# A change to a kernel

A Trainium2 kernel in raw Bass for eight cores. Each change is traced through the code before it is run; then its result is given, and at the end why.

## The inputs

From the reference program:

~~~python
kernel_name = 'mk_recurrent_d2_jaxref_1024_1cded3'
~~~

The reference program's inputs, by name, type and shape, before any split over the cores:

~~~text
L0_attn_x: float32 [8, 2048, 1024]
L0_attn_Wq: float32 [16, 64, 1024]
L0_attn_bq: float32 [16, 64]
L0_attn_Wk: float32 [16, 64, 1024]
L0_attn_bk: float32 [16, 64]
L0_attn_Wv: float32 [16, 64, 1024]
L0_attn_bv: float32 [16, 64]
L0_ffn_w_gate: float32 [2816, 1024]
L0_ffn_w_up: float32 [2816, 1024]
L0_ffn_w_down: float32 [1024, 2816]
L1_attn_norm_w: float32 [1024]
L1_attn_A_w: float32 [1024, 1024]
L1_attn_A_b: float32 [1024]
L1_attn_B_w: float32 [1024, 1024]
L1_attn_C_w: float32 [1024, 1024]
L1_attn_D_w: float32 [1024, 1024]
L1_attn_out_w: float32 [1024, 1024]
L1_attn_out_b: float32 [1024]
L1_ffn_norm_weight: float32 [1024]
L1_ffn_gate_w: float32 [8, 1024]
L1_ffn_w1: float32 [8, 2048, 1024]
L1_ffn_b1: float32 [8, 2048]
L1_ffn_w2: float32 [8, 1024, 2048]
L1_ffn_b2: float32 [8, 1024]
~~~

## The kernel

This version passes the check below. Parts that the changes do not touch are left out, as marked.

~~~python
import itertools
import numpy as np
import ml_dtypes
import concourse.bass as bass
import concourse.mybir as mybir
from concourse.bass_types import AP
from concourse.bass_utils import run_bass_kernel_spmd
F32 = mybir.dt.float32
BF16 = mybir.dt.bfloat16
I32 = mybir.dt.int32
I16 = mybir.dt.int16
AF = mybir.ActivationFunctionType
ALU = mybir.AluOpType
AX = mybir.AxisListType
B, S, D = 8, 2048, 1024
NT = S // 128
ND = D // 128
# ... lines 18 to 23 left out
KB = 1024
# ... lines 25 to 54 left out
def run_block(nc, sems, narrative):
    with nc.Block() as block:
        @block.sync
        def _(e):
            narrative(Prog("sync", e, sems))
        @block.gpsimd
        def _(e):
            narrative(Prog("gpsimd", e, sems))
        @block.tensor
        def _(e):
            narrative(Prog("tensor", e, sems))
        @block.vector
        def _(e):
            narrative(Prog("vector", e, sems))
        @block.scalar
        def _(e):
# ... lines 71 to 73 left out
SEM_NAMES = ["sx0", "sx1", "sw0", "sw1", "sw2", "sw3", "gw0", "gw1", "gw2",
             "gw3", "gpd", "sac", "sb2", "ted", "ved", "sed", "std0", "std1",
             "stx0", "stx1", "pod", "scs", "zfs", "lxc", "bvs", "xls", "sls",
             "wdl", "tls", "zls", "zst", "tst", "tris", "obrs"]
SEM_GROUPS = {"rings": 8, "wfs": 4, "ows": 2, "xts": 8, "xrs": 3, "b2s": 2, "oss": 2, "gas": 4,
              "fin": 4, "wqs": 10, "lxs": 5, "lxg": 4, "wls": 3, "wss": 2, "sos": 2, "wgs": 6,
              "x1l": 2, "x1w": 2}
SEM_NAMES += [f"{g}{i}" for g, n in SEM_GROUPS.items() for i in range(n)]
class _NSWrap:
# ... lines 83 to 85 left out
    def alloc_sbuf_tensor(self, name, shape, dtype, **kw):
        return self._nc.alloc_sbuf_tensor(self._pfx + name, shape, dtype, **kw)
# ... lines 88 to 100 left out
def done_by(inst, ctr, n=1):
    inst.then_inc(ctr.h, n)
    return (ctr, ctr.bump(n))
def after(eng, *tokens):
    for t in tokens:
        if t is not None:
            eng.wait_ge(t[0].h, t[1])
def make_consts(nc):
# ... lines 109 to 142 left out
    for n in ("rstd", "c0", "a1", "c1", "a2", "c2", "rq", "m1", "m2", "mx", "wt1", "wt2"):
# ... lines 144 to 150 left out
    const("ps2", [128, NT], I32)
    const("cnt", [128, 1], F32)
    const("cry", [128, 4], F32)
    const("flag", [128, 1], I32)
    return cs, cur[0]
CAP = 640
# ... lines 157 to 163 stand in the diff
    x_h = dram["x1"]
    w_h = dram["wabcd_t"]
    o_h = dram["out"]
    xs_h = dram["xs"]
    os_h = dram["os"]
    w1_h = dram["w1T"]
# ... lines 170 to 174 left out
    mv, bst, rstd, c0, a1, c1, a2, c2, rq = (cs[n] for n in (
        "mv", "bs1", "rstd", "c0", "a1", "c1", "a2", "c2", "rq"))
    nn, sq, rr, lg, pw, mneg = (cs[n] for n in ("nn", "sq", "rr", "lg", "pw", "mneg"))
    m1, m2, mx, wt1, wt2, ps1, ps2, cnt, flag = (cs[n] for n in (
        "m1", "m2", "mx", "wt1", "wt2", "ps1", "ps2", "cnt", "flag"))
    W8 = NT * NE
    def place(name, shape, dtype, off):
        return nc.alloc_sbuf_tensor_at(pfx + name, shape, dtype, offset=off)
    zTa = big
    hTa = big + 32 * KB
    ra = big + 64 * KB
    qa = big + 128 * KB
    assert qa + 64 * KB <= SBUF_END, qa + 64 * KB
    zT = place("zT", [128, NT * D], BF16, zTa)
    hT = place("hT", [128, ND * S], BF16, hTa)
    tall = place("tall", [128, NT * D], BF16, big + 132 * KB)
    ta, oh1, oh2, rk = (place(n, [128, W8], F32, qa + 64 * KB + 512 * i)
                        for i, n in enumerate(("ta", "oh1", "oh2", "rk")))
    msk = place("msk", [128, W8], BF16, qa + 66 * KB)
    obr = place("obr", [1, D], BF16, qa + 62 * KB)
    ring = [place(f"ring{i}", [128, 4096], BF16, ra + 8 * KB * (3, 4, 5, 6, 7, 0, 1, 2)[i])
            for i in range(8)]
    hTe = place("hTe", [128, 16 * CAP], BF16, qa)
    b2b = [place(f"b2b{i}", [128, D], F32, qa + (20 + 4 * i) * KB) for i in range(2)]
    ost = [place(f"ost{i}", [128, D], F32, qa + (28 + 4 * i) * KB) for i in range(2)]
    xTe = [place(f"xTe{i}", [128, ND * CAP], BF16, qa + (46 - 10 * i) * KB)
           for i in range(2)]
    xrow = [place(f"xrow{i}", [128, D], BF16, qa + (56 + 2 * i) * KB) for i in range(3)]
    def gate_set(tag, goff, woff, foff):
        gs = {}
        for k, n in enumerate("abcd"):
            gs[n] = [place(f"g{n}{tag}{i}", [128, 512], F32,
                           goff + (4 * k + 2 * i) * KB) for i in range(2)]
        gs["wb"] = [place(f"wb{tag}{i}", [128, 4 * D], BF16, o) for i, o in enumerate(woff)]
        gs["wf"] = [place(f"wf{tag}{i}", [128, D], F32, o) for i, o in enumerate(foff)]
        return gs
# ... lines 211 to 226 stand in the diff
        return AP(b.tensor, b.offset, [list(b.ap[0]), [1, n], [0, w]])
    def r3(t):
        return t[:].rearrange("p (t e) -> p t e", e=NE)
    def rc3(k):
        b = rcs[:]
        return AP(b.tensor, b.offset + k * NE, [list(b.ap[0]), [0, NT], [1, NE]])
# ... lines 233 to 235 left out
    def start(p, bank, fb_free, bufs, k_nw2, k_id, k_pw):
        V, A, T, G, Y = p.ve, p.se, p.te, p.gp, p.sy
# ... lines 238 to 241 left out
        k_tri = done_by(G.dma_start(out=tri[:], in_=dram["tri"].ap()), p.tris, 16)
# ... lines 243 to 245 left out
        k_gw = done_by(V.tensor_tensor(
            gws[:].rearrange("p (j e) -> p j e", e=NE),
            gwf[:].rearrange("p (j e) -> p j e", e=NE), b3(nw2a, ND, NE),
            ALU.mult), p.ved)
# ... lines 250 to 256 left out
        def norm(t, x_, k_x1, k_x1f):
# ... lines 258 to 265 left out
            V.tensor_scalar(mneg[:, 0:1], mean, -1.0, None, ALU.mult)
            V.tensor_scalar(rr[:, 0:1], var, 1e-5, None, ALU.add)
# ... lines 268 to 270 left out
            V.tensor_tensor(sq[:, 1:2], var, sq[:, 0:1], ALU.mult)
            V.drain()
            V.tensor_scalar(rr[:, 1:2], sq[:, 1:2], 1e-5, None, ALU.add)
            V.tensor_scalar(rr[:, 2:3], sq[:, 1:2], 1e-6, None, ALU.add)
            k = done_by(V.tensor_scalar(rr[:, 3:4], sq[:, 1:2], 1e-5, None, ALU.add), p.ved)
            after(G, k, k_pw)
            k = done_by(G.tensor_tensor(nn[:], rr[:], pw[:], ALU.pow), p.pod)
            yield
            after(A, k)
            def scaled(out, in_, by):
                return A.activation(out, in_, AF.Identity, scale=by)
            A.activation(rstd[:, col], nn[:, 0:1], AF.Identity, scale=1.0)
# ... lines 283 to 285 left out
            k = done_by(scaled(c0[:, col], mneg[:, 0:1], nn[:, 0:1]), p.sed)
            after(A, k)
            scaled(c1[:, col], c0[:, col], nn[:, 1:2])
            k = done_by(scaled(c2[:, col], c0[:, col], nn[:, 2:3]), p.sed)
            after(A, k, k_ztr.get(t - 1))
            k_z = done_by(A.activation(zb[:], x_[:], AF.Identity, bias=c1[:, col],
                                       scale=a1[:, col]), p.sed)
            after(A, k_t.get(t - 1))
            k_x1f[t] = done_by(A.activation(xr[:], x_[:], AF.Identity, bias=c2[:, col],
                                            scale=a2[:, col]), p.sed)
            after(G, k_x1f[t], k_tst.get(t - 1), k_nw2 if t == 0 else None)
            k_t[t] = done_by(G.tensor_tensor(tb[:], xr[:], nw2b[:], ALU.mult), p.pod)
# ... lines 298 to 300 left out
            yield
# ... lines 302 to 313 left out
            yield
# ... lines 315 to 322 left out
            fb_free[b] = k_lg[t] = done_by(V.tensor_scalar(
                lg[:, t * NE:(t + 1) * NE], pq[b][:, 0:NE], rq[:, col], None, ALU.mult),
                p.ved)
            yield
        ab_tok = {}
# ... lines 328 to 331 left out
        def load_abcd(nk, w, gs, *room):
            i = wf_n.get(id(gs), 0)
            wf_n[id(gs)] = i + 1
            sl = i % len(gs["wf"])
            after(Y, wf_free.get((id(gs), sl)), *room)
            k_wf[nk, w] = sl, done_by(Y.dma_start(out=gs["wf"][sl][:], in_=w_h.ap()[nk, w]),
                                      p.wfs[sl], 16)
        def cast_abcd(nk, w, gs, *room):
            wb = gs["wb"][nk % len(gs["wb"])]
            sl, k = k_wf[nk, w]
            after(V, k, ab_free.get(nk - len(gs["wb"])), *room)
            wf_free[id(gs), sl] = ab_tok[nk, w] = done_by(V.tensor_tensor(
                wb[:, w * D:(w + 1) * D].rearrange("p (j n) -> p j n", j=ND),
                gs["wf"][sl][:].rearrange("p (j n) -> p j n", j=ND), b3(nwa, ND, 128),
                ALU.mult), p.ved)
        k_bank = {}
# ... lines 348 to 353 stand in the diff
            after(Y, k_zst[4 * c + 3], k_zst[4 * c + 2], *room)
# ... lines 355 to 366 stand in the diff
                    inst = T.matmul(bank[:], wb[:, w * D + j * 128: w * D + (j + 1) * 128],
                                    strided_ap(zT, ch * 4 * D + j * 128,
# ... lines 369 to 386 stand in the diff
                    else:
                        inst = A.activation(g_[:], bank[:], AF.Sigmoid)
# ... lines 389 to 395 stand in the diff
                    V.drain()
                    if nk < K0:
                        V.tensor_copy(cry[:, nk:nk + 1], carry[nk])
# ... lines 399 to 408 stand in the diff
        def load_piece():
            k = piece_next[0]
            if k >= 8 * NE:
                return
            piece_next[0] += 1
            e, i = k // 8, k % 8
            if k >= 8:
                after(G, piece_free[k - 8])
# ... lines 417 to 425 left out
                    [:, 4 * q:4 * q + 4, :]
            piece_tok[k] = done_by(G.dma_start(out=d_, in_=s_), sem, 16)
        l1 = L1()
        l1.norm = norm
        l1.k_bank = k_bank
        l1.load_z = load_z
# ... lines 432 to 439 stand in the diff
            after(Y, k_dn, k_lg[last], k_t[last], k_zst[last], k_zst[last - 1],
                  k_xst[last], k_xst[last - 1])
            for c in range(4):
                after(Y, k_tst[4 * c + 3])
                k_tl[c] = done_by(Y.dma_start(
                    out=tall[:, c * 4 * D:(c + 1) * 4 * D].rearrange("p (t d) -> p t d", t=4),
                    in_=dram["trow"].ap()[c * 512:(c + 1) * 512, :]
                    .rearrange("(t p) d -> p t d", p=128)), p.xts[4 + c], 16)
            after(G, k_dn)
            k_cast = done_by(G.dma_start(out=obr[:], in_=dram["outb_row"].ap()), p.obrs, 16)
            def top(src, one, best):
# ... lines 451 to 454 left out
                V.tensor_tensor(r3(rk), r3(rk), rc3(0), ALU.mult)
# ... lines 456 to 460 left out
            after(V, k_lg[last])
            top(lg, oh1, m1)
            V.scalar_tensor_tensor(ta[:], oh1[:], -1e30, lg[:], ALU.mult, ALU.add)
            V.drain()
            top(ta, oh2, m2)
            k_m = done_by(V.tensor_tensor(msk[:], oh1[:], oh2[:], ALU.add), p.ved)
# ... lines 467 to 475 stand in the diff
                                start=False, stop=(s == NT - 1))
            done_by(inst, p.ted)
            ctp = pq[6]
            for tc in range(NT):
                inst = T.matmul(ctp[:, 0:NE], ones[:], msk[:, tc * NE:(tc + 1) * NE],
                                start=(tc == 0), stop=(tc == NT - 1))
            k_rk = done_by(inst, p.ted)
            after(V, k_rk)
            V.tensor_scalar(ta[:], rkp[:, 0:W8], float(CAP), 1e6, ALU.is_ge, ALU.mult)
            V.tensor_tensor(r3(rk), rkp[:, 0:W8].rearrange("p (t e) -> p t e", e=NE),
                            rc3(1), ALU.add)
            V.tensor_reduce(cnt[:], ctp[:, 0:NE], axis=AX.X, op=ALU.max)
            V.drain()
            V.tensor_tensor(rk[:], rk[:], ta[:], ALU.add)
            V.tensor_scalar(flag[:], cnt[:], float(CAP), None, ALU.is_gt)
            V.drain()
            V.tensor_tensor(oh1[:], oh1[:], rk[:], ALU.mult)
            V.tensor_tensor(oh2[:], oh2[:], rk[:], ALU.mult)
            V.drain()
            V.tensor_reduce(m1[:], r3(oh1), axis=AX.X, op=ALU.add)
            V.tensor_reduce(m2[:], r3(oh2), axis=AX.X, op=ALU.add)
            V.drain()
            V.tensor_copy(ps1[:], m1[:])
            k_pos = done_by(V.tensor_copy(ps2[:], m2[:]), p.ved)
            last_slot = G.to_reg(SLOTS - 1)
            after(G, k_pos, k_fill)
            for tc in range(NT):
                after(G, k_tl[tc // 4])
                for ps in (ps1, ps2):
                    k_sc = done_by(G.indirect_dma_start(
# ... lines 506 to 513 stand in the diff
            V.tensor_scalar(wt1[:], wt2[:], 1.0, None, ALU.add)
            V.drain()
# ... lines 516 to 522 stand in the diff
            n_row = [0]
            blocks = [(e, blk) for e in range(NE) for blk in range(NBLK)]
            k_row = {}
            def load_rows():
                k = n_row[0]
                if k == len(blocks):
# ... lines 529 to 549 stand in the diff
            k_b2 = {}
            b2_free = {}
            def load_b2(e):
                after(Y, b2_free.get(e - 2), k_sc if e < 2 else None)
                k_b2[e] = done_by(Y.dma_start(
                    out=b2b[e % 2][:],
                    in_=b2_h.ap()[:, e * D:(e + 1) * D].partition_broadcast(128)),
# ... lines 557 to 566 stand in the diff
            k_mm2 = {}
            k_o = {}
            ost_n = [0]
            for e in range(NE):
                load_b2(e)
                if e == NE - 1:
                    k_room = xrow_free[(NE * NBLK - 1) % 3]
                    for w in (3, 1, 0, 2):
                        load_abcd(K0, w, g2nd, k_room)
                    for w in (3, 1, 0, 2):
                        cast_abcd(K0, w, g2nd, k_room)
                after(T, k_xT[e])
                for hc in range(16):
# ... lines 580 to 582 left out
                    after(T, k_bank.get(b), k_bank.get(b + 1))
# ... lines 584 to 591 left out
                    k_mm = done_by(inst, p.ted)
                    if hc % 4 == 3:
                        piece_free[e * 8 + hc // 4] = k_mm
                        load_piece()
                    after(A, k_mm, k_sc if e == 0 and hc == 0 else None)
                    k_bank[b] = k_bank[b + 1] = k_h[e] = done_by(A.activation(
                        hTe[:, hc * CAP:(hc + 1) * CAP].rearrange("p (n c) -> p n c", n=2),
                        two_banks(b), AF.Gelu, bias=b1s[:, e * 16 + hc: e * 16 + hc + 1]),
# ... lines 600 to 603 left out
                for blk in range(NBLK):
                    o_ = ost[ost_n[0] % 2]
                    k_o_free = k_o.get(ost_n[0] - 2)
                    for half in range(2):
                        b = 4 + (blk % 2) * 2 + half
                        after(T, k_mm2.get(b))
                        for hc in range(16):
                            inst = T.matmul(
                                pq[b][:],
                                hTe[:, hc * CAP + blk * 128: hc * CAP + (blk + 1) * 128],
                                ring[4 + hc // 4][:, (hc % 4) * D + half * 512:
                                                  (hc % 4) * D + (half + 1) * 512],
                                start=(hc == 0), stop=(hc == 15))
                        k_mm = done_by(inst, p.ted)
                        after(V, k_mm, k_b2[e])
                        if half == 0:
                            after(V, k_o_free, k_sc if e == 0 and blk == 0 else None)
                        k_mm2[b] = done_by(V.tensor_tensor(
                            o_[:, half * 512:(half + 1) * 512], pq[b][:],
                            b2b[e % 2][:, half * 512:(half + 1) * 512], ALU.add), p.ved)
                    s0 = e * CAP + blk * 128
                    after(Y, k_mm2[b])
# ... lines 626 to 628 left out
                    if e + 1 < NE:
                        turn_rows(e + 1, blk)
                        load_rows()
                b2_free[e] = k_mm2[b]
                for q in range(4):
                    piece_free[e * 8 + 4 + q] = k_mm
                for q in range(4):
                    load_piece()
# ... lines 637 to 687 stand in the diff
                k_ow[i] = done_by(G.dma_start(
# ... lines 689 to 700 stand in the diff
                if nk == ND - 2:
                    load_ow(0, ab_free[nk])
                    load_ow(1, ab_tok[ND - 1, 2])
            k_ab = ab_free[ND - 1]
            k_ps = {}
# ... lines 706 to 712 stand in the diff
                    k_x2[tc] = done_by(Y.dma_start(
                        out=xt2[tc % 4][:], in_=x_h.ap()[tc * 128:(tc + 1) * 128, :]),
                        p.xts[tc % 4], 16)
            for tc in range(3):
                load_x(tc)
# ... lines 718 to 730 stand in the diff
                        inst = T.matmul(pq[b][:], hT[:, j * S + tc * 128: j * S + (tc + 1) * 128],
                                        owT[j // 4][:, (j % 4) * D + half * 512: (j % 4) * D + (half + 1) * 512],
                                        start=False, stop=(j == ND - 1))
                    k_y = done_by(inst, p.ted)
                    after(V, k_y, k_n)
                    o_ = ot[r][:, half * 512:(half + 1) * 512]
                    k_ps[b] = done_by(V.tensor_tensor(o_, pq[b][:], o_, ALU.add), p.ved)
                V.drain()
                after(V, k_gy[tc])
                k_m = done_by(V.tensor_tensor(ot[r][:], ot[r][:], gy[:, tc * D:(tc + 1) * D],
                                              ALU.mult), p.ved)
                after(G, k_m, k_x2[tc])
                k_x2f[tc] = done_by(G.tensor_tensor(ot[r][:], ot[r][:], xt2[r][:], ALU.add),
                                    p.pod)
                after(Y, k_x2f[tc])
                k_st[tc] = done_by(Y.dma_start(out=o_h.ap()[tc * 128:(tc + 1) * 128, :],
                                               in_=ot[r][:]), p.fin[r], 16)
            after(Y, *(k_st[NT - 4 + i] for i in range(4)))
            return flag
        l1.rest = rest
# ... lines 751 to 753 left out
def make_l0(nc, dram, pq, psum, cs, big, make_l1_, pfx="a_"):
    x_h = dram["x"]
# ... lines 756 to 759 left out
    def place(name, shape, dtype, off):
        return nc.alloc_sbuf_tensor_at(pfx + name, shape, dtype, offset=off)
# ... lines 762 to 765 left out
    w_at = big
# ... lines 767 to 808 left out
    def narrative(p):
        V, A, T, G, Y = p.ve, p.se, p.te, p.gp, p.sy
        for t, h in ((ident, "ident"), (negm, "negm")):
            k_id = done_by(G.dma_start(out=t[:], in_=dram[h].ap()), p.gpd, 16)
# ... lines 813 to 817 left out
        for i, (n, g, col, w) in enumerate(pieces):
            k_w[n, g] = done_by(G.dma_start(
# ... lines 820 to 822 left out
            if (n, g) == ("v", 0):
                k_bv = done_by(G.dma_start(
# ... lines 825 to 830 left out
        def load_x(i):
# ... lines 832 to 834 left out
            k_ld[i] = done_by(Y.dma_start(out=(xf + [xt2])[n][:],
                                          in_=x_h.ap()[i * 128:(i + 1) * 128, :]), p.lxs[n], 16)
# ... lines 837 to 847 left out
        def bn(i):
# ... lines 849 to 856 left out
            k = done_by(V.tensor_scalar(ve0[:, i:i + 1], mv0[:, 2 * i + 1:2 * i + 2], 1e-5,
                                        None, ALU.add), p.ved)
            after(G, k, k_pw)
            k = done_by(G.tensor_tensor(rs0[:, i:i + 1], ve0[:, i:i + 1], pw[:, 0:1],
                                        ALU.pow), p.pod)
            yield
            after(V, k)
            k_st[i] = done_by(V.scalar_tensor_tensor(
                nm0[:, i:i + 1], mv0[:, 2 * i:2 * i + 1], -1.0, rs0[:, i:i + 1],
                ALU.mult, ALU.mult), p.ved)
# ... lines 867 to 882 left out
        def norm_tile(i):
            buf = (xf + [xt2])[x_buf(i)]
            after(A, k_ld[i], k_st[i], k_tr.get(i - 2))
            k_xf[i] = done_by(A.activation(xnb[i % 2][:], buf[:], AF.Identity,
                                           bias=nm0[:, i:i + 1], scale=rs0[:, i:i + 1]),
                              p.sed)
        def turn_tile(i):
# ... lines 890 to 892 left out
            assert c < 2 or all(tag in done for tag, _ in chunk_tasks(c - 2))
            after(T, k_xf[i], k_id if i == 0 else None)
            for j in range(ND):
                inst = T.transpose(bk[:, j * 128:(j + 1) * 128],
                                   xnb[i % 2][:, j * 128:(j + 1) * 128], ident[:])
                if j == 3:
                    yield
# ... lines 900 to 904 left out
            yield
        def qk_group(which, c, hp):
# ... lines 907 to 910 left out
            for j in range(ND):
# ... lines 912 to 915 left out
                if j % 2 == 1 and j < ND - 1:
                    yield
# ... lines 918 to 920 left out
            if which == "q":
                after(A, qk_last.get(c - 2))
                fb_free[b] = k_q[c, hp] = done_by(A.activation(
                    dst[:, hp * 512:(hp + 1) * 512], pq[b], AF.Identity,
                    bias=bqs[:, hp:hp + 1], scale=0.125), p.sed)
            else:
                fb_free[b] = k_k[c, hp] = done_by(A.activation(
                    dst[:, hp * S + c * 512: hp * S + (c + 1) * 512], pq[b], AF.Identity,
                    bias=bks[:, hp:hp + 1], scale=1.0), p.sed)
            yield
# ... lines 931 to 980 left out
        k_row = {}
# ... lines 982 to 1028 left out
        def x_norm(t):
            after(A, k_ld[t])
            k_xf[t] = done_by(A.activation(qb[2][:, 0:D], qb[2][:, 0:D], AF.Identity,
                                           bias=nm0[:, t:t + 1], scale=rs0[:, t:t + 1]), p.sed)
# ... lines 1033 to 1042 left out
        def load_unit(u):
            if u < len(units):
                src, w, _ = units[u]
# ... lines 1046 to 1049 left out
        def turn_unit(u, k):
            _, w, dst = units[u]
# ... lines 1052 to 1071 left out
        def quant_units():
            load_unit(0)
            load_unit(1)
            k_m = {}
# ... lines 1076 to 1123 left out
        gs = [bn(i) for i in range(4)]
# ... lines 1125 to 1315 left out
        l1 = new_l1(p, bank, fb_free, dict(zb=zb, zTt=zTt, tb=tb, xr=xr, nw2b=nw2b), k_nw2, k_id, k_pw)
# ... lines 1317 to 1320 left out
        k_hT = {}
        k_dn = {}
# ... lines 1323 to 1328 left out
        k_gs = {}
        k_xst = {}
        k_sbf = {}
        def x_turn(t):
# ... lines 1333 to 1340 left out
            fb_free[b] = k_xqT[t] = done_by(A.activation(xqT[t % 2][:], bk, AF.Identity,
                                                         scale=1.0), p.sed)
        def gate_up(t, s):
# ... lines 1344 to 1348 left out
            for half in range(2):
                after(T, k_h.get((half, s % 2)))
                for j in range(ND):
                    inst = T.matmul(pq[b + half][:, 0:w], xqT[t % 2][:, j * 128:(j + 1) * 128],
                                    strided_ap(wg, (2 * i0 + half) * D + j * 128,
# ... lines 1354 to 1356 left out
                if half == 0:
# ... lines 1358 to 1364 left out
            k_h[1, s % 2] = k_g[hf] = done_by(V.tensor_tensor(d_, pq[b + 1][:, 0:w], d_,
                                                              ALU.mult), p.ved)
        def h_turn(t, hf):
# ... lines 1368 to 1370 left out
            for c0, n in ((11 * hf, 8), (11 * hf + 8, 3)):
                b = bank()
                bk = pq[b].bitcast(BF16)
                for c in range(n):
                    o0 = (c0 + c - 11 * hf) * 128
# ... lines 1376 to 1378 left out
                after(A, k, k_dn.get(t - 1))
                fb_free[b] = k_hT[t] = done_by(A.activation(
                    hqT[:, c0 * 128:(c0 + n) * 128], bk[:, 0:n * 128], AF.Identity, scale=1.0),
                    p.sed)
        def tail_loads(t):
# ... lines 1384 to 1388 left out
            after(Y, k_x1f.get(t - 2), k_xst.get(t - 2))
            k_x1l[t] = done_by(Y.dma_start(out=x1t[t % 2][:],
                                           in_=x_h.ap()[t * 128:(t + 1) * 128, :]),
                               p.x1l[t % 2], 16)
        def down(t, half):
            after(T, k_hT[t], k_wd if t == 0 else None, k_gs.get(t - 1))
            for c in range(NI):
                inst = T.matmul(pq[4 + half], hqT[:, c * 128:(c + 1) * 128],
                                strided_ap(wd, half * 4 * FFN_I + c * 128,
                                           [[FFN_I, 4], [1, 128]]),
                                start=(c == 0), stop=(c == NI - 1))
            k_dn[t] = done_by(inst, p.ted)
        def gate_silu(t):
            after(A, k_dn[t], k_sg.get(t - 1))
            k_gs[t] = done_by(A.activation(gb[:], psum[:, 2048:3072], AF.Silu), p.sed)
        def residual(t):
            after(V, k_gs[t], k_sl[t])
            k_sbf[t] = k = done_by(V.tensor_tensor(gb[:], gb[:], sb[:], ALU.mult), p.ved)
            after(G, k, k_x1l[t])
            k_sg[t] = k_x1[t] = done_by(G.tensor_tensor(x1t[t % 2][:], x1t[t % 2][:], gb[:],
                                                        ALU.add), p.pod)
        def x1_store(t):
            after(Y, k_x1[t])
            k_xst[t] = done_by(Y.dma_start(out=x1_h.ap()[t * 128:(t + 1) * 128, :],
                                           in_=x1t[t % 2][:]), p.x1w[t % 2], 16)
        k_zero = done_by(G.memset(zt[:], 0.0), p.pod)
# ... lines 1415 to 1428 left out
        k_fill = None
        for t in range(NT):
            prev, more, done_, last_ = t > 0, t + 1 < NT, t > 1, t == NT - 1
            nrm = l1.norm(t - 2, x1t[t % 2], k_x1, k_x1f) if done_ else iter(())
            if done_:
                gate_silu(t - 2)
# ... lines 1435 to 1468 left out
            k_fill = zero_piece(t - 2) or k_fill
            next(nrm, None)
# ... lines 1471 to 1477 left out
            next(nrm, None)
# ... lines 1479 to 1487 left out
            next(nrm, None)
# ... lines 1489 to 1491 left out
            next(nrm, None)
            k_c[1] = quant_c(k, 1, HW)
        l1.k_bank.update({0: k_h[0, 0], 1: k_h[1, 0], 2: k_h[0, 1], 3: k_h[1, 1]})
        t = NT - 1
        gate_silu(t - 1)
# ... lines 1497 to 1505 left out
        l1.group(0, 0)
        nrm = l1.norm(t - 1, x1t[(t - 1) % 2], k_x1, k_x1f)
        next(nrm)
# ... lines 1509 to 1514 left out
        next(nrm)
        next(nrm)
        down(t, 1)
        next(nrm)
        gate_silu(t)
        residual(t)
        after(G, k_dn[t])
        for i in range(3):
            l1.load_piece()
        x1_store(t)
        l1.cast_w(1, 0)
        l1.cast_w(1, 2)
        l1.load_w(2, 3)
        l1.load_w(2, 1)
# ... lines 1529 to 1545 stand in the diff
    p.ve.bn_stats(stt[:, 6:12], xtile[:, 512:1024])
    p.ve.drain()
    p.ve.bn_aggr(stt[:, 12:14], stt[:, 0:12])
    p.ve.drain()
    p.ve.tensor_scalar(stt[:, 14:15], stt[:, 13:14], eps, None, ALU.add) \
        .then_inc(p.ved.h, 1)
# ... lines 1552 to 1558 left out
    p.ve.scalar_tensor_tensor(stt[:, 12:13], stt[:, 12:13], -1.0,
                              stt[:, 15:16], ALU.mult, ALU.mult) \
# ... lines 1561 to 1563 left out
    inst = p.se.activation(xn_out, xtile, AF.Identity,
                           bias=stt[:, 12:13], scale=stt[:, 15:16])
    if out2 is not None:
        inst = p.se.activation(out2, xtile, AF.Identity,
                               bias=stt[:, 12:13], scale=stt[:, 15:16])
    return inst
def make_l1_attn(nc, dram, pq, pfx="c_"):
    x_h = dram["x1"]
# ... lines 1572 to 1587 left out
    owT = nc.alloc_sbuf_tensor("owT", [128, ND * D], BF16)
# ... lines 1589 to 1592 left out
    obr = nc.alloc_sbuf_tensor("obr", [1, D], BF16)
# ... lines 1594 to 1603 left out
    def narrative(p):
# ... lines 1605 to 1612 left out
        for j in range(ND):
            p.gp.dma_start(out=owT[:, j * D:(j + 1) * D],
# ... lines 1615 to 1623 left out
        for (dst, row) in ((nwb, nwr), (obb, obr)):
            for vh in range(2):
# ... lines 1626 to 1633 left out
                p.se.activation(dst[:, vh * 512:(vh + 1) * 512], bank[:],
                                AF.Identity, scale=1.0).then_inc(p.sed.h, 1)
                se_bc.append(p.sed.bump())
# ... lines 1637 to 1644 left out
        for i in range(NT):
# ... lines 1646 to 1649 left out
            p.sy.dma_start(out=xt[sl][:], in_=x_h.ap()[i * 128:(i + 1) * 128, :]) \
# ... lines 1651 to 1657 left out
            se_xn.append(p.sed.bump())
# ... lines 1659 to 1667 left out
            p.ve.tensor_scalar(stt[:, 1:2], stt[:, 0:1], 1.0 / D, 1e-5,
                               ALU.mult, ALU.add).then_inc(p.ved.h, 1)
# ... lines 1670 to 1680 left out
            p.ve.tensor_tensor(tmp[:], xn1t[sl][:], nwb[:], ALU.mult) \
# ... lines 1682 to 1684 left out
            p.se.activation(xn2b[sl][:], tmp[:], AF.Identity,
                            scale=stt[:, 2:3]).then_inc(p.sed.h, 1)
# ... lines 1687 to 1689 left out
            ve_x2.append(p.ved.v)
# ... lines 1691 to 1699 left out
            te_tr.append(p.ted.bump())
# ... lines 1701 to 1704 left out
            ve_evac.append(p.ved.bump())
# ... lines 1706 to 1712 left out
        for nk in range(ND):
# ... lines 1714 to 1726 left out
            for w in range(4):
                for ch in range(4):
                    bank = pq[(w * 4 + ch) % 2]
                    if not (nk == 0 and w == 0 and ch < 2):
                        p.te.wait_ge(p.sed.h, se_ev[(w * 4 + ch - 2) % 100]
                                     if False else se_gprev2)
                    for j in range(ND):
                        inst = p.te.matmul(
                            bank[:],
                            wsl[sl][:, (w * ND + j) * 128:(w * ND + j + 1) * 128],
                            xn2T[:, j * S + ch * 512: j * S + (ch + 1) * 512],
# ... lines 1738 to 1741 left out
                    if w == 0:
                        p.se.wait_ge(p.ved.h, ve_dbprev) if ve_dbprev else None
                        p.se.activation(ga[:, ch * 512:(ch + 1) * 512], bank[:],
                                        AF.Sigmoid, bias=ab_sb[:, nk:nk + 1]) \
                            .then_inc(p.sed.h, 1)
                    elif w == 1:
                        p.se.activation(gb_[:, ch * 512:(ch + 1) * 512], bank[:],
                                        AF.Identity, scale=1.0).then_inc(p.sed.h, 1)
                    elif w == 2:
                        p.se.activation(gc[:, ch * 512:(ch + 1) * 512], bank[:],
                                        AF.Sigmoid).then_inc(p.sed.h, 1)
                    else:
                        p.se.activation(gd[:, ch * 512:(ch + 1) * 512], bank[:],
                                        AF.Sigmoid).then_inc(p.sed.h, 1)
# ... lines 1756 to 1765 left out
            p.ve.tensor_tensor(hT[:, nk * S:(nk + 1) * S], gc[:], hs_[:],
                               ALU.mult).then_inc(p.ved.h, 1)
# ... lines 1768 to 1771 left out
        for tc in range(NT):
            sl = tc % 2
            b0 = pq[2 + (tc % 2) * 2]
# ... lines 1775 to 1821 left out
def make_l1_ffn(nc, dram, pq, pfx="d_"):
    x_h = dram["x1"]
# ... lines 1824 to 1860 left out
    def narrative(p):
# ... lines 1862 to 1880 left out
        for vh in range(2):
# ... lines 1882 to 1887 left out
            p.se.activation(nwb[:, vh * 512:(vh + 1) * 512], bank[:],
                            AF.Identity, scale=1.0).then_inc(p.sed.h, 1)
# ... lines 1890 to 1895 left out
        for i in range(NT):
# ... lines 1897 to 1912 left out
            p.ve.tensor_scalar(stt[:, 1:2], stt[:, 0:1], 1.0 / D, 1e-6,
                               ALU.mult, ALU.add).then_inc(p.ved.h, 1)
# ... lines 1915 to 1929 left out
            p.se.activation(tb[sl][:], tmp[:], AF.Identity,
                            scale=stt[:, 2:3]).then_inc(p.sed.h, 1)
# ... lines 1932 to 1951 left out
        for tc in range(NT):
# ... lines 1953 to 1964 left out
            p.se.activation(gl[:, tc * NE:(tc + 1) * NE], bank[:, 0:NE],
                            AF.Identity, scale=1.0).then_inc(p.sed.h, 1)
# ... lines 1967 to 1969 left out
        for tc in range(NT):
# ... lines 1971 to 1996 left out
            p.ve.tensor_scalar(c8, c8, gsc[:, 12:13], None, ALU.mult) \
# ... lines 1998 to 2006 left out
        for e in range(NE):
# ... lines 2008 to 2014 left out
            for q in range(4):
# ... lines 2016 to 2025 left out
                w1qv.append((sq, sq.bump(16)))
# ... lines 2027 to 2035 left out
            for vh in range(2):
# ... lines 2037 to 2041 left out
                p.se.activation(b2b[:, vh * 512:(vh + 1) * 512], bank[:],
                                AF.Identity, scale=1.0).then_inc(p.sed.h, 1)
                se_b2prev = p.sed.bump()
            for hf in range(4):
# ... lines 2046 to 2048 left out
                for hc in range(NHC2):
# ... lines 2050 to 2067 left out
                    p.se.activation(
                        hTh[:, hc * 512:(hc + 1) * 512],
                        bank[:], AF.Gelu, bias=b1s[:, e * 16 + hc: e * 16 + hc + 1]) \
# ... lines 2071 to 2076 left out
                for tr in range(4):
                    tc = hf * 4 + tr
                    for dh in range(2):
# ... lines 2080 to 2100 left out
                        p.ve.scalar_tensor_tensor(a_sl, bank[:], ce, a_sl,
                                                  ALU.mult, ALU.add)
                        p.ve.drain()
                        p.ve.scalar_tensor_tensor(
                            a_sl, b2b[:, dh * 512:(dh + 1) * 512], ce, a_sl,
                            ALU.mult, ALU.add).then_inc(p.ved.h, 1)
# ... lines 2107 to 2116 left out
        for tc in range(NT):
# ... lines 2118 to 2123 left out
            p.sy.dma_start(out=xt[sl][:], in_=x_h.ap()[tc * 128:(tc + 1) * 128, :]) \
# ... lines 2125 to 2144 left out
            p.ve.tensor_tensor(otb[sl][:], s1b[sl][:], tdst, ALU.mult)
            p.ve.drain()
            p.ve.tensor_tensor(otb[sl][:], xt[sl][:], otb[sl][:], ALU.add) \
# ... lines 2148 to 2173 left out
def build_fused():
# ... lines 2175 to 2186 left out
    base = nc.sbuf_base
    narrC = make_l1_attn(nc, dram, pq)
    nc.sbuf_base = base
    narrD = make_l1_ffn(nc, dram, pq)
    nc.sbuf_base = base
    cs, big = make_consts(nc)
# ... lines 2193 to 2200 stand in the diff
            phase_barrier(p)
            narrD(p)
    run_block(nc, sems, narrative)
    return nc
def _prep_inputs(inputs):
    x = np.ascontiguousarray(np.asarray(inputs["L0_attn_x"], dtype=np.float32))
# ... lines 2207 to 2278 left out
~~~

## The check

Each version is built for the chip and then run in the instruction-level simulator with its race detector on. The run must end, and the outputs must be finite and agree with the reference within bounds. A version can fail by a data race, a semaphore race, a deadlock, NaN or inf, wrong values, a read of memory that it has not written, or a refusal by the build. The simulator fills memory that was never written with NaN and refuses most reads of bytes that still belong to an earlier tile.

## Change 1, to the kernel above

~~~diff
--- before.py
+++ after.py
@@ -157,7 +157,7 @@
 NBLK = CAP // 128
 SLOTS = NE * CAP
 HALF = CAP // 2
-K0 = 3
+K0 = 4
 class L1:
     pass
 def make_l1(nc, dram, pq, cs, big, spare, pfx="e_"):
@@ -211,16 +211,18 @@
     cry = cs["cry"]
     fin = qa + 68352
     assert fin + 8 * KB <= SBUF_END
-    g1st = gate_set("p", hTa + 12 * KB, [big + (60 + 8 * i) * KB for i in range(K0)],
+    g1st = gate_set("p", hTa + 12 * KB, [big + (60 + 8 * i) * KB for i in range(3)],
                     (spare, hTa + 8 * KB, big + 84 * KB))
-    g2nd = gate_set("q", qa, (qa + 36 * KB, qa + 46 * KB),
+    g2nd = gate_set("q", qa, (qa + 46 * KB, qa + 36 * KB),
                     (qa + 54 * KB, qa + 58 * KB, fin, fin + 4 * KB))
+    ga3 = [place(f"ga3{i}", [128, 512], F32, fin + 2 * i * KB) for i in range(2)]
+    sg = place("sg", [128, D], F32, qa + 32 * KB)
     gy = place("gy", [128, NT * D], F32, ra)
     gb0 = [place(f"gb0{i}", [128, D], F32, qa + (16 + 8 * i) * KB) for i in range(2)]
     gb1 = [place(f"gb1{i}", [128, D], F32, qa + (20 + 8 * i) * KB) for i in range(2)]
     xt2 = [place(f"xt2{i}", [128, D], F32, zTa + i * 4 * KB) for i in range(4)]
     ot = [place(f"ot{i}", [128, D], F32, zTa + (16 + i * 4) * KB) for i in range(4)]
-    owT = [place(f"owT{i}", [128, ND * D // 2], BF16, qa + (36 + 18 * i) * KB)
+    owT = [place(f"owT{i}", [128, ND * D // 2], BF16, qa + (46 + 8 * i) * KB)
            for i in range(2)]
     def b3(t, n, w):
         b = t[:]
@@ -348,6 +350,7 @@
         k_g = {n: {} for n in "abcd"}
         n_ch = [0]
         k_hT = {}
+        k_hs = {}
         k_zl = {}
         carry = {}
         def load_z(c, *room):
@@ -355,12 +358,13 @@
             k_zl[c] = done_by(Y.dma_start(out=zT[:, c * 4 * D:(c + 1) * 4 * D],
                                           in_=dram["z_img"].ap()[:, c * 4 * D:(c + 1) * 4 * D]),
                               p.xts[c], 16)
-        def group(nk, ch, gs):
+        def group(nk, ch, gs, *room):
             wb = gs["wb"][nk % len(gs["wb"])]
             r = n_ch[0] % 2
             n_ch[0] += 1
+            b0 = 4 * r if nk >= K0 else 0
             for n, w in (("d", 3), ("b", 1), ("a", 0), ("c", 2)):
-                b = "dbac".index(n)
+                b = b0 + "dbac".index(n)
                 bank = pq[b]
                 after(T, k_bank.get(b), ab_tok[nk, w], k_zl[ch])
                 for j in range(ND):
@@ -369,18 +373,19 @@
                                                [[D, 4], [1, 128]]),
                                     start=(j == 0), stop=(j == ND - 1))
                 k_mm = done_by(inst, p.ted)
-                g_ = gs[n][r]
+                g_ = ga3[r] if (n, nk) == ("a", 3) else gs[n][r]
                 if n == "b":
                     after(V, k_mm, k_g["d"][r])
                     k_bank[b] = k_g["b"][r] = done_by(V.tensor_tensor(
                         g_[:], bank[:], gs["d"][r][:], ALU.mult), p.ved)
                     V.drain()
+                    yield
                     continue
                 if n == "d":
                     after(A, k_mm, k_g["b"].get(r))
                     inst = A.activation(g_[:], bank[:], AF.Sigmoid)
                 else:
-                    after(A, k_mm, k_hT.get(r))
+                    after(A, k_mm, k_hT.get(r), *room)
                     if n == "a":
                         inst = A.activation(g_[:], bank[:], AF.Sigmoid,
                                             bias=abs_[:, nk:nk + 1])
@@ -389,7 +394,7 @@
                 k_bank[b] = k_g[n][r] = done_by(inst, p.sed)
                 if n == "a":
                     after(V, k_g["a"][r])
-                    V.tensor_tensor_scan(gs["b"][r][:], gs["a"][r][:], gs["b"][r][:],
+                    V.tensor_tensor_scan(gs["b"][r][:], g_[:], gs["b"][r][:],
                                          zcol[:] if ch == 0 else carry[nk],
                                          ALU.mult, ALU.add)
                     carry[nk] = gs["b"][r][:, 511:512]
@@ -399,10 +404,14 @@
                         carry[nk] = cry[:, nk:nk + 1]
                 elif n == "c":
                     after(V, k_g["c"][r])
-                    k_hT[r] = done_by(V.tensor_tensor(
+                    k_hT[r] = k_hs[nk, ch] = done_by(V.tensor_tensor(
                         hT[:, nk * S + ch * 512: nk * S + (ch + 1) * 512],
                         gs["c"][r][:], gs["b"][r][:], ALU.mult), p.ved)
+                yield
             ab_free[nk] = k_mm
+        def whole(*a):
+            for _ in group(*a):
+                pass
         piece_tok = {}
         piece_free = {}
         piece_next = [0]
@@ -432,8 +441,9 @@
         l1.load_piece = load_piece
         l1.load_w = lambda nk, w, *room: load_abcd(nk, w, g1st, *room)
         l1.cast_w = lambda nk, w, *room: cast_abcd(nk, w, g1st, *room)
-        l1.group = lambda nk, ch: group(nk, ch, g1st)
-        def rest(k_dn, k_xst, k_fill):
+        l1.group = lambda nk, ch: whole(nk, ch, g1st)
+        l1.parts = lambda nk, ch: group(nk, ch, g1st)
+        def rest(k_dn, k_gs, k_xst, k_fill):
             last = NT - 1
             load_z(3)
             k_tl = {}
@@ -467,9 +477,11 @@
             k_wt = done_by(V.tensor_tensor(wt2[:], m2[:], m1[:], ALU.subtract), p.ved)
             for w in (0, 2):
                 cast_abcd(2, w, g1st)
-            group(1, 0, g1st)
+            for w in (3, 1, 0):
+                load_abcd(3, w, g1st)
+            whole(1, 1, g1st)
             rkp = pq[7]
-            after(T, k_m, k_tri)
+            after(T, k_m, k_tri, k_gs)
             T.matmul(rkp[:, 0:W8], tri[:], msk[:], start=True, stop=False)
             for s in range(1, NT):
                 inst = T.matmul(rkp[:, s * NE:W8], ones[:], msk[:, 0:W8 - s * NE],
@@ -506,8 +518,15 @@
                         out=xs_h.ap(), out_offset=bass.IndirectOffsetOnAxis(ps[:, tc:tc + 1], 0),
                         in_=tall[:, tc * D:(tc + 1) * D], in_offset=None,
                         bounds_check=last_slot, oob_is_err=False), p.scs, 16)
-            for nk, ch in ((1, 1), (1, 2), (0, 3), (1, 3), (2, 0), (2, 1), (2, 2), (2, 3)):
-                group(nk, ch, g1st)
+            for nk, ch in ((1, 2), (0, 3), (1, 3)):
+                whole(nk, ch, g1st)
+            for w in (3, 1):
+                cast_abcd(3, w, g1st)
+            load_abcd(3, 2, g1st)
+            whole(2, 0, g1st)
+            for w in (0, 2):
+                cast_abcd(3, w, g1st)
+            whole(2, 1, g1st)
             after(A, k_wt)
             k_ex = done_by(A.activation(wt2[:], wt2[:], AF.Exp), p.sed)
             after(V, k_ex)
@@ -516,7 +535,6 @@
             V.reciprocal(wt1[:], wt1[:])
             V.drain()
             V.tensor_tensor(wt2[:], wt2[:], wt1[:], ALU.mult)
-            k_first = k_hT[(n_ch[0] - 1) % 2]
             xrow_free = {}
             k_xT = {}
             bank_tr = {}
@@ -529,21 +547,21 @@
                     return
                 n_row[0] += 1
                 e, blk = blocks[k]
-                after(Y, xrow_free.get(k % 3), k_sc if k < 3 else None)
+                after(Y, xrow_free.get(k % 3), *((k_sc, ab_tok[3, 2]) if k < 3 else ()))
                 s0 = e * CAP + blk * 128
                 k_row[k] = done_by(Y.dma_start(
                     out=xrow[k % 3][:], in_=xs_h.ap()[s0:s0 + 128, :]), p.xrs[k % 3], 16)
             def turn_rows(e, blk):
                 k = e * NBLK + blk
                 row = xrow[k % 3]
-                b = blk % 4
+                b = blk % 4 + (4 if e == 0 else 0)
                 bank = pq[b][:].bitcast(BF16)
-                after(T, k_row[k], k_bank.get(b))
+                after(T, k_row[k], k_bank.get(b), k_pos if k == 0 else None)
                 for j in range(ND):
                     inst = T.transpose(bank[:, j * 128:(j + 1) * 128],
                                        row[:, j * 128:(j + 1) * 128], ident[:])
                 k_tt = xrow_free[k % 3] = done_by(inst, p.ted)
-                after(A, k_tt, k_first if k == 0 else None)
+                after(A, k_tt, ab_tok[3, 2] if k == 0 else None)
                 k_bank[b] = k_xT[e] = done_by(A.activation(
                     strided_ap(xTe[e % 2], blk * 128, [[CAP, ND], [1, 128]]),
                     bank.rearrange("p (j c) -> p j c", j=ND), AF.Identity, scale=1.0), p.sed)
@@ -557,10 +575,26 @@
                     p.b2s[e % 2], 16)
             for blk in range(3):
                 load_rows()
-            for blk in range(NBLK):
-                turn_rows(0, blk)
-                load_rows()
-            after(G, k_first)
+            for nk, ch in ((2, 2), (2, 3), (3, 0), (3, 1)):
+                whole(nk, ch, g1st, k_dn, k_fill)
+            whole(3, 2, g1st)
+            turn_rows(0, 0)
+            load_rows()
+            turn_rows(0, 1)
+            load_rows()
+            last_g = group(3, 3, g1st)
+            next(last_g)
+            next(last_g)
+            turn_rows(0, 2)
+            load_rows()
+            next(last_g)
+            turn_rows(0, 3)
+            load_rows()
+            for _ in last_g:
+                pass
+            turn_rows(0, 4)
+            load_rows()
+            after(G, k_hs[3, 3])
             for i in range(3):
                 load_piece()
             k_h = {}
@@ -637,51 +671,63 @@
             k_moe = k_mm
             k_oall = [k_o[ost_n[0] - 2], k_o[ost_n[0] - 1]]
             k_gy = {}
-            gb_free = {}
             k_xg = {}
+            k_xn = {}
+            k_in = {}
+            k_mix = {}
+            def load_gate_x(tc):
+                if tc < NT:
+                    after(Y, k_moe if tc == 0 else None, k_xn.get(tc - 8))
+                    k_xg[tc] = done_by(Y.dma_start(
+                        out=gy[:, tc * D:(tc + 1) * D],
+                        in_=x_h.ap()[tc * 128:(tc + 1) * 128, :]), p.xts[tc % 8], 16)
             def gather_pair(tc):
+                if tc >= NT:
+                    return
                 r = tc % 2
-                after(Y, k_moe if tc == 0 else None)
-                k_xg[tc] = done_by(Y.dma_start(
-                    out=gy[:, tc * D:(tc + 1) * D], in_=x_h.ap()[tc * 128:(tc + 1) * 128, :]),
-                    p.xts[tc % 8], 16)
                 after(G, *(k_oall if tc == 0 else ()))
-                after(G, gb_free.get(tc - 2))
-                ks = []
+                after(G, k_mix.get(tc - 2))
+                k_in[tc] = []
                 for n, (ps, buf) in enumerate(((ps1, gb0), (ps2, gb1))):
-                    ks.append(done_by(G.indirect_dma_start(
+                    k_in[tc].append(done_by(G.indirect_dma_start(
                         out=buf[r][:], out_offset=None, in_=os_h.ap(),
                         in_offset=bass.IndirectOffsetOnAxis(ps[:, tc:tc + 1], 0),
                         bounds_check=last_slot, oob_is_err=False), p.gas[2 * r + n], 16))
-                return ks
-            def gate_tile(tc, ks):
+            def gate_norm(tc):
+                g_ = gy[:, tc * D:(tc + 1) * D]
+                after(A, k_xg[tc])
+                k_xn[tc] = done_by(A.activation(g_, g_, AF.Identity, bias=c0[:, tc:tc + 1],
+                                                scale=rstd[:, tc:tc + 1]), p.sed)
+            def gate_mix(tc):
                 r = tc % 2
                 g_ = gy[:, tc * D:(tc + 1) * D]
-                after(A, k_xg[tc])
-                k = done_by(A.activation(g_, g_, AF.Identity, bias=c0[:, tc:tc + 1],
-                                         scale=rstd[:, tc:tc + 1]), p.sed)
-                after(V, k, *ks)
+                after(V, k_xn[tc], *k_in[tc])
                 V.scalar_tensor_tensor(g_, gb0[r][:], wt1[:, tc:tc + 1], g_,
                                        ALU.mult, ALU.add)
                 V.drain()
-                k = done_by(V.scalar_tensor_tensor(g_, gb1[r][:], wt2[:, tc:tc + 1], g_,
-                                                   ALU.mult, ALU.add), p.ved)
-                after(A, k)
-                k = done_by(A.activation(gb1[r][:], g_, AF.Sigmoid), p.sed)
+                k_mix[tc] = done_by(V.scalar_tensor_tensor(
+                    g_, gb1[r][:], wt2[:, tc:tc + 1], g_, ALU.mult, ALU.add), p.ved)
+            def gate_silu(tc):
+                g_ = gy[:, tc * D:(tc + 1) * D]
+                after(A, k_mix[tc], k_gy.get(tc - 1))
+                k = done_by(A.activation(sg[:], g_, AF.Sigmoid), p.sed)
                 after(G, k)
-                k_gy[tc] = gb_free[tc] = done_by(G.tensor_tensor(g_, g_, gb1[r][:], ALU.mult),
-                                                 p.pod)
-            k_pair = {}
+                k_gy[tc] = done_by(G.tensor_tensor(g_, g_, sg[:], ALU.mult), p.pod)
             for tc in range(2):
-                k_pair[tc] = gather_pair(tc)
+                load_gate_x(tc)
+                gather_pair(tc)
             seen = [0]
             def gate_step():
+                tc = seen[0]
                 seen[0] += 1
-                tc = seen[0] - 3
-                if 0 <= tc < NT:
-                    gate_tile(tc, k_pair[tc])
-                    if tc + 2 < NT:
-                        k_pair[tc + 2] = gather_pair(tc + 2)
+                load_gate_x(tc + 2)
+                if 0 <= tc - 3 < NT:
+                    gate_silu(tc - 3)
+                if 0 <= tc - 2 < NT:
+                    gate_mix(tc - 2)
+                    gather_pair(tc)
+                if tc < NT:
+                    gate_norm(tc)
             k_ow = {}
             def load_ow(i, k):
                 after(G, k)
@@ -689,12 +735,13 @@
                     out=owT[i][:].rearrange("p (j n) -> p j n", j=4),
                     in_=dram["outwT"].ap()[i * 512:(i + 1) * 512, :]
                     .rearrange("(j p) n -> p j n", p=128)), p.ows[i], 16)
+            k_bank.update(k_mm2)
             for nk in range(K0, ND):
                 order_ = (3, 1, 0, 2) if nk + 1 < ND else ()
                 for w in order_:
                     load_abcd(nk + 1, w, g2nd)
                 for ch in range(4):
-                    group(nk, ch, g2nd)
+                    whole(nk, ch, g2nd)
                     if order_:
                         cast_abcd(nk + 1, order_[ch], g2nd)
                     gate_step()
@@ -706,7 +753,7 @@
             k_x2 = {}
             k_x2f = {}
             k_st = {}
-            after(T, k_ow[0], k_ow[1], k_hT[0], k_hT[1], k_cast)
+            after(T, k_ow[0], k_ow[1], k_cast)
             def load_x(tc):
                 if tc < NT:
                     after(Y, k_ab if tc == 0 else None, k_x2f.get(tc - 4))
@@ -718,13 +765,17 @@
             for tc in range(NT):
                 r = tc % 4
                 load_x(tc + 3)
+                if tc < 3:
+                    gate_step()
+                if tc % 4 == 0:
+                    after(T, k_hs[ND - 1, tc // 4])
                 after(A, k_x2[tc], k_st.get(tc - 4), k_ab if tc == 0 else None)
                 k_n = done_by(A.activation(ot[r][:], xt2[r][:], AF.Identity,
                                            bias=c0[:, tc:tc + 1], scale=rstd[:, tc:tc + 1]),
                               p.sed)
                 for half in range(2):
-                    b = 4 + (tc % 2) * 2 + half
-                    after(T, k_ps.get(b), k_mm2.get(b))
+                    b = (tc % 2) * 2 + half
+                    after(T, k_ps.get(b), k_bank.get(b))
                     T.matmul(pq[b][:], ones[0:1, :], obr[:, half * 512:(half + 1) * 512],
                              start=True, stop=False)
                     for j in range(ND):
@@ -1529,17 +1580,28 @@
         l1.group(0, 1)
         nrm = l1.norm(t, x1t[t % 2], k_x1, k_x1f)
         next(nrm)
+        g = l1.parts(0, 2)
+        next(g)
+        next(g)
+        next(nrm)
+        next(g)
+        next(g)
+        next(g, None)
         l1.cast_w(2, 3)
         l1.cast_w(2, 1)
         l1.load_w(2, 0)
         l1.load_w(2, 2)
-        l1.group(0, 2)
+        g = l1.parts(1, 0)
+        next(g)
+        next(g)
         next(nrm)
-        next(nrm)
+        next(g)
+        next(g)
+        next(g, None)
         next(nrm)
         for i in range(2):
             l1.load_piece()
-        return l1, k_dn[NT - 1], k_xst, k_fill
+        return l1, k_dn[NT - 1], k_gs[NT - 1], k_xst, k_fill
     return narrative
 def _emit_layernorm(p, xn_out, xtile, stt, eps=1e-5, out2=None):
     p.ve.bn_stats(stt[:, 0:6], xtile[:, 0:512])
@@ -2193,8 +2255,8 @@
     layer0 = make_l0(nc, dram, pq, psum, cs, big,
                      lambda spare: make_l1(nc, dram, pq, cs, big, spare))
     def narrative(p):
-        l1, k_dn, k_xst, k_fill = layer0(p)
-        over = l1.rest(k_dn, k_xst, k_fill)
+        l1, k_dn, k_gs, k_xst, k_fill = layer0(p)
+        over = l1.rest(k_dn, k_gs, k_xst, k_fill)
         with p.eng.If(p.eng.value_load(over[0:1, 0:1])):
             phase_barrier(p)
             narrC(p)
~~~

### Trace

1. Hunks in diff order.
- `K0` goes from 3 to 4.
- `g1st` keeps three `wb`. `g2nd` swaps its two `wb`. New: `ga3` at `fin`, `sg` at qa+32K. `owT` moves to qa+46K and qa+54K.
- `k_hs` is added. `group` becomes a generator with `room` and with `b0 = 4 * r` for late nk. `a` of nk 3 goes to `ga3`. `whole` drains the generator.
- `rest` takes `k_gs`. nk 3 loads and casts use `wfs`. `load_rows` and `turn_rows` get new waits, and expert 0 turns in banks 4-7.
- The gate path is split into load, gather, norm, mix and silu. `k_bank.update(k_mm2)` is added.
- The final projection uses banks 0-3, waits per chunk on `k_hs`, and runs three more `gate_step` calls.
- The layer-0 tail interleaves `parts(0, 2)` and `parts(1, 0)` with `nrm`. `k_gs` is returned.

2. Does the generator run to its end? The yields are after d, after b (before `continue`), after a and after c, so four. `next` four times plus `next(g, None)` reaches `ab_free[nk] = k_mm`. For `last_g`: two, one, then the `for`. `nrm` had 1+3 calls and now has 1+1+1+1, matching the four yields in `norm`. Counts agree.

3. Are all groups present? Tail: (0,0), (0,1), (0,2), (1,0). Rest: (1,1), (1,2), (0,3), (1,3), (2,0), (2,1), (2,2), (2,3), (3,0) to (3,3). That is 16, with ch ascending within each nk, so `carry` is right. `cry` is [128, 4], so column 3 exists. n_ch is 16 when nk 4 starts, so r is 0.

4. Does hT of nk 3 overwrite live gates? hT row nk is 4 KiB, so nk 3 is hTa+12K..16K, exactly `gap0` and `gap1`. Their last reader is the scan of (2,3) on V. The first overwrite is V's multiply in (3,0), later on V's FIFO and behind a drain. nk 3 writes its own a into `ga3`, and the scan now reads `g_`. b, c and d lie at hTa+16K..28K, under nk 4 to 6, written only with `g2nd`. Reuse of `ga3[r]` waits `k_hT.get(r)`. Closed.

5. Who else owns `fin`..fin+4K? `msk` ends at qa+66K+256 = 67840, below 68352. `g2nd` wf slot 2 is loaded in expert 7, behind `k_room`. The older layer-0 tenants are in lines left out. A's write waits for `k_dn` and `k_fill`. It also follows `ab_tok[3, 0]`, whose load sits on Y behind `k_lg[last], k_t[last], k_zst[last]` and `k_xst[last]`. That ordering is broad.

6. wf slots for nk 3: loads 12, 13, 14, 15 take slots 0, 1, 2, 0. Slot 1 is hTa+8K..12K, which is hT of nk 2. (3,1) is cast on V before `whole(2, 0)`, the first writer there, so this holds. Slot 2 waits for cast (2,2), traced just before. Load (3,2) comes after cast (3,3) in the code, so `wf_free` has the right token. wb for nk 3 is 3 % 3 = 0; the cast waits `ab_free[0]`, and `whole(0, 3)` precedes it. Good.

7. Slot 0 is `spare`, whose address is in lines left out. It is now alive until `ab_tok[3, 2]`. The first xrow loads and the first xTe write wait on that token. `tall` (qa+4K..36K) and `obr` have no such wait; whether `spare` meets them cannot be read.

8. Pieces: 3+2 early ones fill rings 0-4, big+88K..128K. Rings 5-7 are big+64K..88K, over the wb slots and wf slot 2. `after(G, k_hs[3, 3])` follows the last matmul of nk 3, and V's casts are older. Covered.

9. PSUM in expert 0's turns. Banks 4 and 5 were last read by Silu; T waits `k_gs` before the rank matmuls. Banks 6 and 7 held `ctp` and `rkp`; V's reads end before `k_pos`, which T awaits at k == 0. Block 4 returns to bank 4 and waits `k_bank[4]`. The expert's second matmuls ask only for `k_mm2.get(b)`, empty at first. Could A still be reading bank 4? No: T waits `k_xT[0]`, A's newest evacuation, and ScalarE is strict FIFO.

10. A cycle? Y's row loads wait for `k_sc` and `ab_tok[3, 2]`. G's scatters wait for V's `k_pos` and Y's earlier `tall` loads. V's cast (3,2) waits on a Y load issued before the rows. No edge comes back. `xrow_free` is set by each turn before the matching load, 3+5 loads as before.

11. Second phase banks. r=0 uses 0-3, last held by Gelu reads recorded in `k_bank`; r=1 uses 4-7, and `k_bank.update(k_mm2)` supplies V's tokens. wb of nk 4 is qa+46K..54K, over xTe0, last read by expert 6; `k_room` is a later T transpose. nk 5 gets qa+36K..44K, over xTe1, and V's cast follows its wait on a nk 4 matmul, so T has left expert 7.

12. owT: nk 6 uses wb 0 (46K..54K) and `load_ow(0, ab_free[6])` waits for it. owT1 is 54K..62K, wf slots 0 and 1; `ab_tok[7, 2]` is the last cast in order 3, 1, 0, 2. nk 7 reads 36K..44K, disjoint. `obr` begins at 62K.

13. Gate pipeline. Step 0: load 2, norm 0. Step 2: load 4, mix 0, gather 2, norm 2. Step 3: silu 0, mix 1, gather 3. Step 15: silu 12, mix 13, norm 15. Steps 16-18: silu 13-15, mixes 14 and 15. That is 16+3 steps, enough. Gather tc waits `k_mix[tc-2]`, after both reads of the pair. `sg` lies over ost1; its first write follows gather 0, which waits `k_oall`. Its reuse waits `k_gy[tc-1]`. `gy` loads wait `k_moe`.

14. Semaphores: `xts[tc % 8]` is reused only after `k_xn[tc-8]`. `load_x(0)` on `xts[0]` waits `k_ab`; T's (7,3) waited on A's evacuations of (7,1), which A issues after norm 11, so loads 8-11 have been consumed. `gas` reuse follows V's wait through `k_mix`.

15. Projection: (7,3) has r=1, banks 4-7, while tile 0 uses 0 and 1, waiting `k_bank` of (7,2). hT reads wait `k_hs[7, tc//4]`; VectorE's FIFO covers smaller nk. xt2 and ot overlay zT behind `k_ab`.

16. Tail: (1,0) now runs before norm stage 4 of tile 15 and writes hTa+4K..5K earlier than before. Whether `zTt`, `tb` or another norm buffer lies there is in lines left out. `cast_w(2, 1)` still precedes `k_lg[last]`. The new operands are legal: ScalarE writes fp32 SBUF, GpSimd touches only SBUF.

17. Weighing: every printed line closes. The riskiest new access is the transposes into banks 4-7, closed by `k_gs`, `k_pos` and `after(T, k_xT[e])`. The remaining doubt is the earlier (1,0) write and the longer life of `spare`, where a miss would be a data race. The forecast is a pass.

Verdict before the run: it passes the check (chance of passing: 77 in 100).

### Result

The version passed the check.

## Why change 1 passed

A near version read memory that it had not written, or went out of bounds:

~~~text
RuntimeError: Attempt to read data for sbuf tensor e_xTe1_165 (id: 178) accessed memory that's potentially conflicting with
  - e_wbq0_191 (line 182, 
~~~

From that version to this one:

~~~diff
--- before.py
+++ after.py
@@ -214,5 +214,5 @@
     g1st = gate_set("p", hTa + 12 * KB, [big + (60 + 8 * i) * KB for i in range(3)],
                     (spare, hTa + 8 * KB, big + 84 * KB))
-    g2nd = gate_set("q", qa, (qa + 36 * KB, qa + 46 * KB),
+    g2nd = gate_set("q", qa, (qa + 46 * KB, qa + 36 * KB),
                     (qa + 54 * KB, qa + 58 * KB, fin, fin + 4 * KB))
     ga3 = [place(f"ga3{i}", [128, 512], F32, fin + 2 * i * KB) for i in range(2)]
@@ -223,5 +223,5 @@
     xt2 = [place(f"xt2{i}", [128, D], F32, zTa + i * 4 * KB) for i in range(4)]
     ot = [place(f"ot{i}", [128, D], F32, zTa + (16 + i * 4) * KB) for i in range(4)]
-    owT = [place(f"owT{i}", [128, ND * D // 2], BF16, qa + (36 + 18 * i) * KB)
+    owT = [place(f"owT{i}", [128, ND * D // 2], BF16, qa + (46 + 8 * i) * KB)
            for i in range(2)]
     def b3(t, n, w):
@@ -678,5 +678,5 @@
             def load_gate_x(tc):
                 if tc < NT:
-                    after(Y, k_moe if tc == 0 else None)
+                    after(Y, k_moe if tc == 0 else None, k_xn.get(tc - 8))
                     k_xg[tc] = done_by(Y.dma_start(
                         out=gy[:, tc * D:(tc + 1) * D],
~~~

The easiest place to break is the first weight cast of the second gate set. Inside expert 7, before that expert's matmuls, `cast_abcd(K0, w, g2nd, k_room)` writes `gs["wb"][nk % len(gs["wb"])]`. Its guard against the tokens' buffer is `k_room`, the last row transpose. That transpose follows expert 6's first-layer matmuls on TensorE, where matmuls complete in program order, but precedes expert 7's.

With `K0 = 3` the index was 1, at qa+46K, over `xTe0`. With `K0 = 4` it is 0. The near version kept `(qa + 36 * KB, qa + 46 * KB)`, so `wbq0` covered qa+36K to 44K, inside `xTe1` (36K to 46K), which expert 7 still had to read. The message names exactly `e_xTe1` and `e_wbq0`. The swapped tuple puts slot 0 back over `xTe0`, whose last reader is expert 6.

The `owT` line moves with it: nk 6 now uses 46K to 54K, which `load_ow(0, ab_free[nk])` awaits. The message does not test that line, nor `k_xn.get(tc - 8)`, which orders reuse of `xts[tc % 8]`; neither of these lines was changed in a run of its own. The deciding rule, that the slot's parity must match the buffer `k_room` frees, comes from the code; the completion order comes from a skill page.

On a chip. No chip run of this version is shown, and a pass in the simulator leaves that open.

The trace in hindsight. Step 11 decided it: "over xTe0, last read by expert 6; `k_room` is a later T transpose". That is the pair the near version broke, though step 17 ranked the transposes into banks 4-7 as the riskiest access. Steps 12 and 14 close the other two altered lines. 

Steps 5, 7 and 16 rest on left-out lines for earlier tenants of `fin`, the address of `spare` and layer-0 buffers. Step 11 also takes the Gelu banks from lines left out. The pass settles these doubts for the simulator only.

To carry over. When a loop's first index changes parity and it picks between two buffers laid over older ones, check which old buffer the first slot now covers and whether the existing wait covers that buffer's last reader.
